# A change to a kernel

A Trainium2 kernel in Tile. Each change is traced through the code before it is run; then its result is given, and at the end why.

## The inputs

From the reference program:

~~~python
kernel_name = 'mk_conv_attn_hybrid_d2_conv_nhwc384_2615e8'
~~~

The reference program's inputs, by name, type and shape:

~~~text
x: float32 [4, 32, 32, 384]
L0_conv_w_q: float32 [384, 384]
L0_conv_b_q: float32 [384]
L0_conv_w_off0: float32 [3, 3, 64, 384]
L0_conv_b_off0: float32 [384]
L0_conv_ln_g: float32 [384]
L0_conv_ln_b: float32 [384]
L0_conv_w_offp: float32 [64, 2]
L0_conv_w_k: float32 [384, 384]
L0_conv_b_k: float32 [384]
L0_conv_w_v: float32 [384, 384]
L0_conv_b_v: float32 [384]
L0_conv_w_out: float32 [384, 384]
L0_conv_b_out: float32 [384]
L0_conv_rpe: float32 [63, 63, 6]
L1_attn_qkv_w: float32 [384, 1152]
L1_attn_qkv_b: float32 [1152]
L1_attn_proj_w: float32 [384, 384]
L1_attn_proj_b: float32 [384]
L1_attn_lambda_k1: float32 [12, 32]
L1_attn_lambda_v1: float32 [12, 32]
L1_attn_lambda_k2: float32 [12, 32]
L1_attn_lambda_v2: float32 [12, 32]
L1_ffn_gate_w: float32 [384, 4]
L1_ffn_gate_b: float32 [4]
L1_ffn_w1: float32 [4, 384, 1536]
L1_ffn_b1: float32 [4, 1536]
L1_ffn_w2: float32 [4, 1536, 384]
L1_ffn_b2: float32 [4, 384]
~~~

## The kernel

This version passes the check below. Parts that the changes do not touch are left out, as marked.

~~~python
import math
from contextlib import ExitStack
import numpy as np
import concourse.bass as bass
import concourse.tile as tile
from concourse import mybir
from concourse.masks import make_identity
from concourse._compat import with_exitstack
F32 = mybir.dt.float32
I32 = mybir.dt.int32
AF = mybir.ActivationFunctionType
ALU = mybir.AluOpType
AX = mybir.AxisListType
PSUM = bass.MemoryType.PSUM
DRAM = bass.MemoryType.DRAM
P = 128
B, HI, WI, NC = 4, 32, 32, 384
N = HI * WI
NB = N // P
CK = NC // P
G, GC = 6, 64
WP = WI + 2
NPIX = (HI + 1) * WP
R_IN = 25
U_LO = 46
U_N = 96
F_N = 64
WIN = 33
WROWS = 33
H1, D1 = 12, 32
E_N, HID = 4, 1536
HC = HID // P
CAP = N * B + 512
ROWS = E_N * CAP + 2048
PHASES = [(0, 512, 1), (1, 512, 4), (2, 512, 4), (3, 512, 4), (3, 256, 3), (3, 128, 9)]
N_BLK = sum(p[2] for p in PHASES)
ORDER = [0, 1, 2, 16, 3, 17, 13, 4, 18, 5, 19, 14, 6, 20, 7, 21, 15, 8, 22, 9, 23, 10, 24, 11, 12]
QUERIES = (0, 20, 40, 60)
CONV = (10, 30, 50, 70)
KEYS = (51, 71, 90, 110)
SHIFT = {
    ("ACT", "H"): 277.68,
    ("ACT", "N", 0, 0): 1451.52,
    ("ACT", "N", 0, 2): 349.27,
    ("ACT", "N", 0, 4): 0.16,
    ("ACT", "N", 1, 0): 160.14,
# ... lines 47 to 53 stand in the diff
    ("ACT", "evac", 0): -142.41,
    ("ACT", "evac", 1): -288.29,
    ("ACT", "evac", 2): 0.81,
    ("ACT", "evac", 3): 5.58,
    ("ACT", "sh"): -4.65,
    ("DVE", "M", 0, 0): 610.92,
    ("DVE", "M", 0, 1): 1280.13,
    ("DVE", "M", 1, 0): 579.61,
    ("DVE", "M", 1, 1): 124.98,
    ("DVE", "M", 2, 0): 30.4,
    ("DVE", "M", 2, 1): 382.43,
    ("DVE", "M", 3, 0): 398.36,
    ("DVE", "N", 0, 0): 80.23,
    ("DVE", "N", 0, 2): 114.62,
    ("DVE", "N", 0, 4): -19.94,
    ("DVE", "N", 1, 0): -102.06,
    ("DVE", "N", 1, 4): 382.43,
# ... lines 71 to 77 stand in the diff
    ("DVE", "N12", 1, 0): 17.06,
    ("DVE", "N12", 1, 4): 122.57,
# ... lines 80 to 86 stand in the diff
    ("DVE", "N13", 1, 0): -12.25,
    ("DVE", "N13", 1, 4): 1083.29,
# ... lines 89 to 95 stand in the diff
    ("DVE", "N14", 1, 0): 837.61,
    ("DVE", "N14", 1, 4): -505.84,
# ... lines 98 to 104 stand in the diff
    ("DVE", "T", 0): -132.69,
    ("DVE", "T", 1): 184.44,
    ("DVE", "T", 2): 69.23,
    ("DVE", "T", 3): -21.31,
    ("DVE", "cols"): 110.29,
    ("DVE", "grp"): -118.14,
    ("DVE", "parts"): -618.26,
    ("DVE", "sh"): -494.49,
    ("DVE", "u"): 120.13,
    ("PE", "C", 0, 0): -219.8,
    ("PE", "C", 0, 1): 1221.26,
    ("PE", "C", 1, 0): -601.56,
    ("PE", "C", 1, 1): 125.27,
    ("PE", "C", 2, 0): 163.53,
    ("PE", "C", 2, 1): 499.54,
    ("PE", "C", 3, 0): -469.66,
    ("PE", "C", 3, 1): 19.64,
    ("PE", "H"): -19.11,
    ("PE", "KV", 0, 0): 536.1,
    ("PE", "KV", 0, 1): 608.69,
    ("PE", "KV", 1, 0): 470.36,
    ("PE", "KV", 1, 1): 42.03,
    ("PE", "KV", 2, 0): 738.44,
    ("PE", "Q", 0, 0): 24.78,
    ("PE", "Q", 0, 1): 54.77,
    ("PE", "Q", 1, 0): 49.62,
    ("PE", "Q", 1, 1): -141.02,
    ("PE", "Q", 2, 0): -117.78,
    ("PE", "Q", 2, 1): -427.5,
    ("PE", "Q", 3, 0): -288.47,
    ("PE", "R"): -592.85,
    ("PE", "S"): -663.4,
    ("PE", "T", 0, 0): -516.91,
    ("PE", "T", 0, 1): 92.17,
    ("PE", "T", 1, 0): -23.67,
    ("PE", "T", 1, 1): -206.48,
    ("PE", "T", 2, 0): 23.68,
    ("PE", "T", 2, 1): 0.67,
    ("PE", "T", 3, 0): -7.27,
    ("PE", "T", 3, 1): -35.53,
    ("PE", "X", 0, 0): 143.92,
    ("PE", "X", 0, 1): 593.48,
    ("PE", "X", 1, 1): -87.37,
    ("PE", "X", 2, 0): -116.45,
    ("PE", "X", 2, 1): 242.36,
    ("PE", "cols"): 323.5,
    ("PE", "grp"): -224.91,
    ("PE", "sh"): 1.82,
    ("PE", "u"): 140.98,
    ("Pool", "G"): 9.05,
    ("Pool", "cols"): 100.05,
    ("Pool", "small"): 63.26,
    ("SP", "K", 0): 1.01,
    ("SP", "K", 1): 14.31,
    ("SP", "K", 2): -76.03,
    ("SP", "Q", 0): 0.17,
    ("SP", "Q", 1): -54.03,
    ("SP", "Q", 2): 13.56,
    ("SP", "Q", 3): -162.72,
    ("SP", "S", 0): -267.33,
    ("SP", "S", 2): 6.88,
    ("SP", "S", 3): 607.67,
    ("SP", "V", 1): -469.73,
    ("SP", "V", 2): -0.18,
    ("SP", "rec", 0): -8.63,
    ("SP", "rec", 1): 369.53,
    ("SP", "rec", 2): 85.75,
    ("SP", "rec", 3): 286.99,
    ("SP", "table"): -1052.97,
    ("SP", "wc"): -25.78,
    ("SP", "wk"): 120.51,
    ("SP", "wq"): -202.88,
    ("SP", "wv"): -27.03,
    ("SP", "x", 0): -1672.57,
    ("SP", "x", 1): -314.43,
    ("SP", "x", 2): -13.71,
    ("SP", "x", 3): 515.59,
}
def group(name, engine):
    if not isinstance(name, tuple):
# ... lines 185 to 262 left out
):
# ... lines 264 to 863 left out
            final["DVE"] = nc.vector.tensor_tensor(widx[b][:, blocks, :], ad, starts[:, blocks, :], ALU.add)
# ... lines 865 to 891 left out
            final["DVE"] = nc.vector.tensor_tensor(
                xss[b, f][:, k4, :].rearrange("p (g c) -> p g c", c=GC),
                d[:, :, :GC], d[:, :, GC:], ALU.add,
            )
# ... lines 896 to 1115 left out
    ) as by, tc.tile_pool(name="b_ps", bufs=1, space=PSUM) as bps, ExitStack() as by_turns:
# ... lines 1117 to 1128 left out
        KP = NB // 2
        NP = KP * len(units)
# ... lines 1131 to 1149 left out
        def rows_of(p, e):
            return slice(free_rows(2 * (p % KP) + e), HI)
        wholes = {}
        state = {}
        def fetch_windows(p):
            if p < NP:
                b, h = units[p // KP]
                for e in range(2):
                    nb = 2 * (p % KP) + e
# ... lines 1159 to 1166 left out
        LAST = KP
        def sample(j, part):
            if part < 3:
                if part == 0:
                    state["ga"] = top["g"].tile([P, G, 2, 2 * GC], F32, tag="ga", name=f"ga{B - 1}_{KP + j}")
                ga = state["ga"]
                for h in range(2 * part, 2 * part + 2):
                    nc.gpsimd.indirect_dma_start(
                        out=ga[:, h].rearrange("p s c -> p (s c)"),
                        out_offset=None,
                        in_=img[B - 1][:, :],
                        in_offset=bass.IndirectOffsetOnAxis(ap=last_at[:, j, h : h + 1], axis=0),
                    )
                return
            ga = state["ga"]
            if part == 3:
                v = ga.rearrange("p g s (e c) -> p (g s e) c", c=GC)
                nc.vector.tensor_tensor(
                    v, v, bc(last_w[:, j].rearrange("p g s e -> p (g s e)"), 2, GC), ALU.mult
                )
            else:
                nc.vector.tensor_tensor(ga[:, :, 0, :], ga[:, :, 0, :], ga[:, :, 1, :], ALU.add)
                nc.vector.tensor_tensor(
                    xss[B - 1, 1][:, j, :].rearrange("p (g c) -> p g c", c=GC),
                    ga[:, :, 0, :GC], ga[:, :, 0, GC:], ALU.add,
                )
        def weight(p, e, i):
            b, h = units[p // KP]
            return bw[b][:, 2 * (p % KP) + e, h, i : i + 1]
# ... lines 1196 to 1240 left out
        def scores(p, step):
            if p >= NP:
                return
            i, kp = divmod(p, KP)
            if step == 0:
                if kp == 0 and i:
# ... lines 1247 to 1252 left out
            for f in range(2):
                at = slice(FULL[f].start + (free_rows(2 * kp + d) * WI if f == 0 else 0), FULL[f].stop)
                z = free_rows(2 * kp + e) * WI if f == 0 else 0
                for q_at in ([slice(0, z), slice(z, 512)] if z and step else [FULL[f]]):
                    for r in range(2):
                        made.append(nc.tensor.matmul(
                            ps[HALF[1 - r], e, q_at], k[HALF[r], 2 * kp + e, :], q[HALF[r], q_at],
# ... lines 1260 to 1294 left out
        def running(p):
            if p < NP:
                i, kp = divmod(p, KP)
                if kp == 1:
                    ms[i] = bm.tile([P, 2, N], F32, tag="m", bufs=1, name=f"m{i}")
                if kp:
                    nc.vector.tensor_tensor(ms[i], Ss[p - 1] if kp == 1 else ms[i], Ss[p], ALU.max)
                if kp == KP - 1:
# ... lines 1303 to 1335 left out
        def minus(p):
            if 0 <= p < NP:
                cols_ = slice(0, own.get(p, N))
                at_ = Ss[p][:, :, cols_]
                state["gate"] = nc.vector.tensor_tensor(at_, at_, bc(pbss[p // KP][:, cols_], 1, 2), ALU.add)
        def minus_rest(p):
            if 0 <= p < NP and p % KP:
                own[p] = c_ = N - (288 if toadd and p % KP == KP - 1 else 448)
                at_ = Ss[p][:, :, c_:]
                i_ = nc.gpsimd.tensor_tensor(at_, at_, bc(pbss[p // KP][:, c_:], 1, 2), ALU.add)
# ... lines 1346 to 1349 left out
        def values(p, part, blocks=range(2)):
            if not 0 <= p < NP:
                return
            i, kp = divmod(p, KP)
            if kp == 0 and part == 0:
                pos[i] = [bps.tile([P, 512], F32, tag=f"o{g}", name=f"po{i}_{g}") for g in range(2)]
            first, last = kp == 0, kp == KP - 1
            for e in blocks:
                for f in range(2):
                    if part == 0:
                        nc.tensor.matmul(
                            pos[i][0][HALF[f], :],
                            vs[i][:, 2 * kp + e, :],
# ... lines 1363 to 1377 left out
        def out_of(p):
            i, kp = divmod(p, KP)
            if 0 <= p < NP and kp == KP - 1:
# ... lines 1381 to 1454 left out
        def project(part):
# ... lines 1456 to 1463 left out
            elif part == 1 and "y" in state:
# ... lines 1465 to 1472 left out
        def last_pieces(part):
            if part == 0 and late and not fetched:
# ... lines 1475 to 1479 left out
                elif what == "k":
# ... lines 1481 to 1485 left out
            elif part == 1 and "late" in state:
# ... lines 1487 to 1490 left out
                elif what == "k":
# ... lines 1492 to 1521 left out
            r = rstd_of(bm, mv[:, :, 1], 1e-5, [P, NB], "c_lnr0")
            for k in range(NB):
                if k in (0, 5):
                    ln = bS.tile([P, 2 * N], F32, tag="S", name=f"c_ln0_{k}")
                at_ = (k % 5) * NC
                t = ln[:, at_ : at_ + NC]
                nc.vector.tensor_scalar(
                    t, x0[:, k, :], mv[:, k, 0:1], r[:, k : k + 1], ALU.subtract, ALU.mult
                )
                yield k, t
        def turn_first(turned, n, tag):
            pt = bps.tile([P, n, 512], F32, tag=tag, name=f"c_tr0_{tag}")
            here = [next(turned) for j in range(n)]
            for j, (k, t) in enumerate(here):
                for c in range(CK):
                    nc.tensor.transpose(
                        pt[:, j, c * P : (c + 1) * P], t[:, c * P : (c + 1) * P], ident
                    )
            for j, (k, t) in enumerate(here):
                nc.scalar.copy(
                    xT0[:, :, k * P : (k + 1) * P],
                    pt[:, j, :NC].rearrange("p (c j) -> p c j", c=CK),
                )
        with tc.manual_schedule(
            engines={
                mybir.EngineType.PE, mybir.EngineType.Activation, mybir.EngineType.DVE,
                mybir.EngineType.Pool,
            }
        ):
            qk[0] = load_qk(units[0])
            for p in range(2):
                fetch_windows(p)
            load_v(0)
            load_v(1)
            nc.sync.dma_start(wo, w_out.rearrange("(a p) d -> p a d", p=P))
            nc.sync.dma_start(bo, bc(b_out, 0, P))
            for p in range(2):
                for e in range(2):
                    upper(p, e)
                    lower(p, e)
                    left(p, e)
                fetch_windows(p + 2)
                if p == 0:
                    scores(0, 0)
                    turn_over(0)
                    scores(0, 1)
            right(0)
            for g in range(NP):
                i, kp = divmod(g, KP)
                if kp == 0:
                    values(g - 5, 0, (0,))
                    spread(i - 1, 0)
                    spread(i - 1, 1)
                    values(g - 5, 0, (1,))
                else:
                    values(g - 5, 0)
                scores(g + 1, 0)
                for e in range(2):
                    upper(g + 2, e)
                for e in range(2):
                    left(g + 2, e)
                if kp == KP - 1:
                    below(g + 2, 1)
                if kp:
                    running(g)
                    if kp == 2:
                        to_queries(i - 2, 1)
                    else:
                        project(1)
                        last_pieces(1)
                turn_over(g + 1)
                values(g - 5, 1)
                if kp == 2:
                    to_channels(i - 2, 0)
                    to_channels(i - 2, 1)
                if g == NP - 1:
                    begun = bps.tile([P, 4, 512], F32, tag="s", name="y_begun")
                    for k in range(2):
                        products(begun[:, k, :], B - 1, k, range(CK - 1))
                if kp == KP - 1:
# ... lines 1602 to 1609 stand in the diff
                if kp == 0:
                    out_of(g - 5)
                elif kp == 1:
                    to_queries(i - 2, 0)
                if kp % 2 == 0:
                    last_pieces(0)
                    project(0)
                for e in range(2):
                    if kp == KP - 1 and e == 1:
                        lower_beside(g + 2, e)
                    else:
                        lower(g + 2, e)
                if kp == KP - 1:
                    highest(i, 1)
                minus_rest(g - 3)
                if g < NP:
                    if kp >= 2:
                        next_rows(1)
# ... lines 1628 to 1639 stand in the diff
                    load_early()
                if g in (NP - 3, NP - 2):
                    for k in range(3 * (g - NP + 3), 3 * (g - NP + 4)):
                        fetched[B - 1, k] = xk = fetch_rows(B - 1, k)
                        toadd.append(xk)
            moments(3)
            last = len(units) - 1
            begun = [begun[:, k, :] for k in range(4)]
            spread(last, 0)
            spread(last, 1)
            for part in range(2):
                values(NP - 5, part)
            minus(NP - 4)
            out_of(NP - 5)
            weights_of(NP - 4)
            minus(NP - 3)
            to_queries(last - 1, 0)
            weights_of(NP - 3)
            to_queries(last - 1, 1)
            for k in (6, 7):
                fetched[B - 1, k] = xk = fetch_rows(B - 1, k)
                toadd.append(xk)
            products(begun[3], B - 1, 3, range(CK - 1))
            for part in range(2):
                values(NP - 4, part)
            minus(NP - 2)
            weights_of(NP - 2)
            for part in range(2):
                values(NP - 3, part)
            minus(NP - 1)
            next_rows(1)
            weights_of(NP - 1)
            for p in range(NP - 2, NP):
                for part in range(2):
                    values(p, part)
            moments(2)
            turned = iter(list(tokens()))
            out_of(NP - 1)
            to_queries(last, 0)
            turn_first(turned, 1, "o0")
            to_queries(last, 1)
            to_channels(last, 0)
            turn_first(turned, 1, "o1")
            to_channels(last, 1)
            waiting.clear()
            turn_first(turned, 1, "o0")
            for k in range(4):
                products(begun[k], B - 1, k, (CK - 1,))
            for k in range(4):
                add_rows_of(k, begun[k])
            py = bps.tile([P, 2, 512], F32, tag="x", name="y_x_4")
            for k in (4, 5):
                products(py[:, k - 4, :], B - 1, k, range(CK))
            for k in (4, 5):
                add_rows_of(k, py[:, k - 4, :])
            turn_first(turned, 1, "o1")
            turn_first(turned, 1, "o0")
            py = bps.tile([P, 4, 512], F32, tag="s", name="y_s_6")
            for k in (6, 7):
                products(py[:, k - 6, :], B - 1, k, range(CK))
            for k in (6, 7):
                add_rows_of(k, py[:, k - 6, :])
            turn_first(turned, 1, "o1")
            turn_first(turned, 2, "x")
    ab_ctx.close()
    xpool = early_ctx.enter_context(tc.tile_pool(name="x", bufs=1))
    xb = [x0]
    for b in range(1, B):
        t = xpool.tile([P, NB, NC], F32, tag=f"x{b}", name=f"xr{b}")
        xb.append(t)
    cw = early_ctx.enter_context(tc.tile_pool(name="c_w", bufs=1))
    projw = cw.tile([P, CK, NC], F32, tag="projw", name="projw")
    nc.sync.dma_start(projw, proj_w.rearrange("(a p) d -> p a d", p=P))
    bproj = cw.tile([P, NC], F32, tag="bproj", name="bproj")
    nc.sync.dma_start(bproj, bc(proj_b, 0, P))
    gm = cw.tile([P, CK, P], F32, tag="gm", name="gm")
    nc.sync.dma_start(gm, bc(c_gauss, 1, CK))
    lam = []
    for n, (lk, lv) in enumerate(((lam_k1, lam_v1), (lam_k2, lam_v2))):
        lt = []
# ... lines 1720 to 2164 left out
    ) as d2p, tc.tile_pool(name="d_h", bufs=1) as dh:
# ... lines 2166 to 2433 left out
        read, sums, written = rows_so_far(first), second_sums(first, 0) + second_sums(first, 1), last_entries()
# ... lines 2435 to 2443 left out
        ):
# ... lines 2445 to 2448 left out
            for j in range(N_BLK):
                d, nxt = ds[j], ds.get(j + 1)
                def hooks(where):
# ... lines 2452 to 2465 left out
                    elif where == "between" and j + 2 < N_BLK:
# ... lines 2467 to 2512 left out
~~~

## The check

Each version is built for the chip and then run in the instruction-level simulator with its race detector on. The run must end, and the outputs must be finite and agree with the reference within bounds. A version can fail by a data race, a semaphore race, a deadlock, NaN or inf, wrong values, a read of memory that it has not written, or a refusal by the build. The simulator fills memory that was never written with NaN and refuses most reads of bytes that still belong to an earlier tile. Tile gives a tile its slot at its first write; tiles of one tag take their slots in the order in which the code first writes them, while other ready work may be reordered; a deadlock over slots is found when the kernel is built.

## Change 1, to the kernel above

~~~diff
--- before.py
+++ after.py
@@ -47,7 +47,7 @@
     ("ACT", "N", 1, 4): 756.03,
     ("ACT", "N", 2, 0): -4.47,
     ("ACT", "N", 2, 4): -339.54,
-    ("ACT", "N", 3, 4): -118.38,
+    ("ACT", "N", 3, 4): -268.38,
     ("ACT", "S", 0): 11.33,
     ("ACT", "S", 1): 85.18,
     ("ACT", "S", 2): 138.23,
@@ -71,7 +71,7 @@
     ("DVE", "N", 2, 0): -13.09,
     ("DVE", "N", 2, 4): -1.51,
     ("DVE", "N", 3, 0): -466.76,
-    ("DVE", "N", 3, 4): 145.95,
+    ("DVE", "N", 3, 4): -4.05,
     ("DVE", "N12", 0, 0): -19.0,
     ("DVE", "N12", 0, 2): -0.08,
     ("DVE", "N12", 0, 4): -61.26,
@@ -80,7 +80,7 @@
     ("DVE", "N12", 2, 0): -6.43,
     ("DVE", "N12", 2, 4): -263.63,
     ("DVE", "N12", 3, 0): -50.38,
-    ("DVE", "N12", 3, 4): -121.96,
+    ("DVE", "N12", 3, 4): -271.96,
     ("DVE", "N13", 0, 0): -52.4,
     ("DVE", "N13", 0, 2): 210.98,
     ("DVE", "N13", 0, 4): 740.01,
@@ -89,7 +89,7 @@
     ("DVE", "N13", 2, 0): -371.11,
     ("DVE", "N13", 2, 4): 17.21,
     ("DVE", "N13", 3, 0): 12.61,
-    ("DVE", "N13", 3, 4): -13.09,
+    ("DVE", "N13", 3, 4): -163.09,
     ("DVE", "N14", 0, 0): 59.95,
     ("DVE", "N14", 0, 2): 153.18,
     ("DVE", "N14", 0, 4): 7.87,
@@ -98,7 +98,7 @@
     ("DVE", "N14", 2, 0): 612.32,
     ("DVE", "N14", 2, 4): -131.11,
     ("DVE", "N14", 3, 0): 222.54,
-    ("DVE", "N14", 3, 4): -179.56,
+    ("DVE", "N14", 3, 4): -329.56,
     ("DVE", "S", 1): -26.89,
     ("DVE", "S", 2): -746.3,
     ("DVE", "S", 3): 51.3,
@@ -1602,8 +1602,8 @@
                     highest(i, 0)
                 if g == NP - 1:
                     products(begun[:, 2, :], B - 1, 2, range(CK - 1))
-                if kp < 2 and 0 < i <= LAST:
-                    sample(i - 1, 3 + kp)
+                if kp in (1, 2) and 0 < i <= LAST:
+                    sample(i - 1, 2 + kp)
                 minus(g - 4)
                 weights_of(g - 4)
                 scores(g + 1, 1)
@@ -1628,12 +1628,14 @@
                     if kp in (1, 2):
                         next_rows(0)
                 fetch_windows(g + 4)
-                if i < LAST and kp:
-                    sample(i, kp - 1)
+                if kp >= 2 and i < LAST:
+                    sample(i, kp - 2)
+                elif kp == 0 and 0 < i <= LAST:
+                    sample(i - 1, 2)
                 if g == NP - 2:
                     moments(3)
                 right(g + 1)
-                if g == LAST * KP + 1:
+                if g == LAST * KP + 2:
                     by_turns.close()
                     top["x"] = by_turns.enter_context(tc.tile_pool(name="b_x", bufs=8))
                 if g == 15 * KP:
~~~

### Trace

1. The diff, hunk by hunk.
   - `SHIFT["ACT","N",3,4]`: -118.38 to -268.38. No buffer named.
   - `SHIFT["DVE","N",3,4]`: 145.95 to -4.05.
   - `("DVE","N12",3,4)`, `("DVE","N13",3,4)` and `("DVE","N14",3,4)`: each lowered by 150.
   - Mid-trip call: `sample(i - 1, 3 + kp)` for kp 0, 1 becomes `sample(i - 1, 2 + kp)` for kp 1, 2. It touches `ga`, `last_w` and `xss[B - 1, 1]`.
   - End-of-trip call: parts 0, 1, 2 at kp 1, 2, 3 become parts 0, 1 at kp 2, 3 and part 2 at kp 0 of the next i. It touches tag `ga`, `last_at` and `img[B - 1]`.
   - `by_turns.close()` and opening pool `b_x` move from `g == LAST * KP + 1` to `+ 2`.

2. Constants. N = 1024, NB = 8, `KP = NB // 2` = 4, `LAST = KP` = 4. Old close at g = 17, new close at g = 18. Both lie before the `g == 15 * KP` = 60 event.

3. Are all five parts issued once per j, in order? First trips: i = 0, kp = 0 and 1 do nothing. g = 2: part 0, j = 0. g = 3: part 1. g = 4 (i = 1, kp = 0): the first condition is false, the `elif` gives `sample(0, 2)`. g = 5: mid-trip `sample(0, 3)`. g = 6: mid-trip `sample(0, 4)`, then at the end `sample(1, 0)`. Middle: g = 10 issues `sample(1, 4)` then `sample(2, 0)`. Last: g = 14 part 0 of j = 3, g = 15 part 1, g = 16 `sample(3, 2)` since `i <= LAST`, g = 17 part 3, g = 18 part 4. At g = 18 the end call needs `i < LAST`, false for i = 4, and kp = 2 misses the `elif`. Four blocks, five parts each, none twice.

4. Is `ga` complete before the multiply? Part 0 writes h 0-1, part 1 h 2-3, part 2 h 4-5, through `for h in range(2 * part, 2 * part + 2)`. That covers G = 6. Part 2 is issued at the end of kp = 0, and part 3 reads all of `ga` in kp = 1. Every write precedes the read in trace order, and Tile orders the gather's completion before the DVE read.

5. Can `state["ga"]` be overwritten while the old tile is needed? The key is reassigned only in part 0, at the end of kp = 2. Part 4 of the previous j reads it mid-trip in the same kp = 2, before. So part 4 sees its own tile. At kp = 0 and kp = 1 the key still holds the tile made at g - 2 and g - 3. No mixing.

6. Could the slot reuse deadlock? The worst case is one buffer. The gather of part 0 at the end of g = 6 waits for the DVE adds of part 4, traced earlier in g = 6. Those adds wait on `ga` and on the part 3 multiply, themselves after gathers at g = 2, 3, 4. Pool's `minus_rest(g - 3)` stands before the gather in the same trip, and a DVE operation ahead of part 4, traced before the gather, does not need anything behind it. The edge runs forwards only.

7. Does a consumer read `xss[B - 1, 1][:, j, :]` too early? Its last write moves from mid-trip kp = 1 to mid-trip kp = 2. Calls between these points that could touch late projections: `project(1)` and `last_pieces(1)` run only where kp is not 2 and stand before the sample call, at kp = 1 ahead even of the old write. `last_pieces(0)` and `project(0)` run under `kp % 2 == 0`, and at kp = 2 stand after the new `sample(i - 1, 4)`. For j = 3 the write is at g = 18 and `last_pieces(0)` of g = 18 follows it. In between are `minus`, `weights_of`, `scores`, `lower`, `minus_rest`, `next_rows(0)`, `fetch_windows`, `right`, `values`, `upper`, `left`, `running`, `turn_over` and the `to_*` calls. The printed parts of these work on attention operands, while some bodies are left out. No printed consumer falls in the gap.

8. Does the pool close before the last use? Part 4 for j = 3 is mid-trip g = 18, and the close stands at the end of g = 18. Keeping 17 would have closed it early; 18 does not. The release depends on the last accessors.

9. Does anything want `top["x"]` between the end of g = 17 and the end of g = 18? Candidates are `next_rows(1)` and `next_rows(0)` at g = 18, kp = 2, above the close. Their bodies are left out. `next_rows(0)` also ran at g = 17 before the old open, so it is guarded by something other than kp. `last_pieces` requires `late and not fetched`, so a late piece starts only while `fetched` is empty. If they read j = 3, finished only at g = 17 in the passing code, a part 0 piece must come at g = 18 or later with `fetched` empty. At i = 4 only a few units are done, and rows for an output projection are wanted after a batch. This points to no fetch by g = 18, though the deciding lines are not printed.

10. Is any operand newly illegal? Shapes and engines in `sample` are unchanged. The gathers stay on Pool, which the Trainium skill gives for indirect DMA, with `ga` in SBUF. The adds stay on DVE with SBUF operands. No PSUM bank is involved.

11. Can the lower SHIFT values reorder a read ahead of its write or form a cycle? The consuming code sits in the left-out region after `def group`. All five (3, 4) entries move by the same 150, so their relative positions on ACT and DVE are kept among themselves. Other entries span -1672.57 to 1451.52, fine-grained like times tuned against a model. A cross-engine cycle would need a key that ignores dependencies or pool slots, which the printed lines do not show. This remains a small residual risk.

12. Weighing. The part sequence, tile key, slot reuse, pool lifetime and late-piece order all close. The riskiest new access is the part 4 write of `xss[B - 1, 1]` at kp = 2, closed by its place above `if kp % 2 == 0: last_pieces(0)`. Open remainders are an early use of `top["x"]` at g = 18 and the unseen use of SHIFT, neither of which shows a fault. The forecast is a pass.

Verdict before the run: it passes the check (chance of passing: 85 in 100).

### Result

The version passed the check. It also gave the right result on a Trainium2 chip.

## Why change 1 passed

A near version read memory that it had not written, or went out of bounds:

~~~text
RuntimeError: Attempt to read data for sbuf tensor ga3_5_4377 (id: 563) accessed memory that's potentially conflicting with
  - ga3_4_4134 (line 1171, id: 529)
~~~

From that version to this one:

~~~diff
--- before.py
+++ after.py
@@ -1629,10 +1629,12 @@
                         next_rows(0)
                 fetch_windows(g + 4)
-                if i < LAST and kp:
-                    sample(i, kp - 1)
+                if kp >= 2 and i < LAST:
+                    sample(i, kp - 2)
+                elif kp == 0 and 0 < i <= LAST:
+                    sample(i - 1, 2)
                 if g == NP - 2:
                     moments(3)
                 right(g + 1)
-                if g == LAST * KP + 1:
+                if g == LAST * KP + 2:
                     by_turns.close()
                     top["x"] = by_turns.enter_context(tc.tile_pool(name="b_x", bufs=8))
~~~

The weak point is `ga = state["ga"]`: parts 3 and 4 use whichever tile the key holds, and part 0 replaces it. The mid-trip calls now run part 3 at kp 1 and part 4 at kp 2. So the next part 0 may come only after part 4, and `if kp >= 2 and i < LAST: sample(i, kp - 2)` puts it at the end of kp 2. At g = 6, `sample(0, 4)` runs first and `sample(1, 0)` after it.

The near version kept `sample(i, kp - 1)`, so `sample(1, 0)` ran at the end of g = 5. At g = 6 `sample(0, 4)` then read the tile of j = 1. The name `ga{B - 1}_{KP + j}` makes j = 0 `ga3_4` and j = 1 `ga3_5`, as in the message. Of six groups, only h 0 and 1 had been gathered in trace order, while the add reads `ga[:, :, 0, :]` over all six. The rest still belonged to `ga3_4`, likely in groups 2 to 5. The rule comes from the code (one key, fetched by name); the refusal comes from the message. Tile orders accesses to a tile and cannot correct the choice of tile.

Part 2 moves to kp 0 through the `elif`, still ahead of part 3. The last part 4 falls at g = 18, before the moved close.

The trace in hindsight. The forecast was right. Step 5 decided it: part 0 reassigns the key only after part 4 of the previous block; steps 3 and 4 supply the trip order and the coverage of all six groups. 

Step 8 says keeping 17 "would have closed it early"; that `top["g"]` belongs to `by_turns` is not printed, and that variant is not run. Step 9 rests on the unprinted bodies of `next_rows` and `last_pieces`, step 7 partly on left-out helper bodies, and step 11 on the unseen use of `SHIFT`. The pass settles these doubts for this version under the check, and the chip run gave the right result too.

To carry over. When the stages of a software pipeline share a tile through one dictionary key, and a late stage moves by a trip, list every stage by trip and check that the stage replacing the key comes after the last stage that reads the old tile.
